# A change to a kernel

A Trainium2 kernel in raw Bass. Each change is traced through the code before it is run; then its result is given, and at the end why.

## The inputs

From the reference program:

~~~python
kernel_name = 'mk_xattn_seq_d2_seqx_r8_e5b3ff'
~~~

The reference program's inputs, by name, type and shape:

~~~text
x: float32 [8, 56, 256]
ctx_2048: float32 [8, 1500, 256]
mask_BxS2_bf1: bool [8, 1500]
L0_xattn_ln1_scale: float32 [256]
L0_xattn_ln1_offset: float32 [256]
L0_xattn_wq1: float32 [256, 2048]
L0_xattn_bq1: float32 [2048]
L0_xattn_wk1: float32 [256, 2048]
L0_xattn_bk1: float32 [2048]
L0_xattn_wv1: float32 [256, 2048]
L0_xattn_bv1: float32 [2048]
L0_xattn_wo1: float32 [2048, 256]
L0_xattn_bo1: float32 [256]
L0_xattn_bias_k1: float32 [1, 1, 16, 128]
L0_xattn_bias_v1: float32 [1, 1, 16, 128]
L0_xattn_ln2_scale: float32 [256]
L0_xattn_ln2_offset: float32 [256]
L0_xattn_wq2: float32 [256, 2048]
L0_xattn_bq2: float32 [2048]
L0_xattn_wk2: float32 [256, 2048]
L0_xattn_bk2: float32 [2048]
L0_xattn_wv2: float32 [256, 2048]
L0_xattn_bv2: float32 [2048]
L0_xattn_wo2: float32 [2048, 256]
L0_xattn_bo2: float32 [256]
L0_xattn_bias_k2: float32 [1, 1, 16, 128]
L0_xattn_bias_v2: float32 [1, 1, 16, 128]
L0_xattn_ln_mlp_scale: float32 [256]
L0_xattn_ln_mlp_offset: float32 [256]
L0_xattn_w_fc1: float32 [256, 1024]
L0_xattn_b_fc1: float32 [1024]
L0_xattn_w_fc2: float32 [1024, 256]
L0_xattn_b_fc2: float32 [256]
L1_xattn_Wq: float32 [256, 256]
L1_xattn_Wk: float32 [256, 256]
L1_xattn_Wv: float32 [256, 256]
L1_xattn_Wo: float32 [256, 256]
L1_xattn_ln_gamma: float32 [256]
L1_xattn_ln_beta: float32 [256]
L1_xattn_gate: float32 [1]
~~~

## The kernel

This version passes the check below. Parts that the changes do not touch are left out, as marked.

~~~python
from contextlib import ExitStack
import concourse.bass as bass
from concourse import mybir
ALU = mybir.AluOpType
ACT = mybir.ActivationFunctionType
F32 = mybir.dt.float32
F16 = mybir.dt.float16
BF16 = mybir.dt.bfloat16
U8 = mybir.dt.uint8
AX_X = mybir.AxisListType.X
B, Q, D, T, H, F = 8, 56, 256, 1500, 16, 1024
P = 128
DC = D // P
NQ = B * Q
R = H * Q
RT = R // P
NT = -(-T // P)
TC = NT * P
# ... lines 19 to 21 left out
NB = 3
# ... lines 23 to 28 left out
KA = D // H
HW = 4
NW = H // HW
WR = HW * Q
WC = HW * KA
# ... lines 34 to 39 left out
JP = NT // PIECES
# ... lines 41 to 43 left out
UNIT = 2 * D
EPS = 1e-5
QK_SCALE = KD ** -0.5 / W_SCALE ** 2
PROB_SCALE = 4096.0
UP = 2.0 ** 14
LAG = 2
# ... lines 50 to 55 stand in the diff
OFF = [sum(SPAN[:w]) for w in range(NW + 1)]
FIRST_TILE = [(w + 1) * WR // P - (1 if (w + 1) * WR % P == 0 else 0) for w in range(NW)]
LAST_WINDOW = [ws[-1] for ws in WINDOWS]
STEP = OFF[1] + WR - BASE[1]
assert all(OFF[w] + w * WR - BASE[w] == w * STEP for w in range(NW))
# ... lines 61 to 71 left out
def build(nc, x_t, ctx_nat, ctx_t, ctx_p, mask, pack, vrows, gate, wq, wk, wv, wo, wkv2, wq2, wo2, w1, w2, scratch, out):
    es = ExitStack()
    with es:
        def sb(name, shape, dt=F32):
            return es.enter_context(nc.sbuf_tensor(name, shape, dt))
        def sem(name):
            return es.enter_context(nc.semaphore(name))
# ... lines 79 to 89 left out
        at = 2 * NT * UNIT // 2
# ... lines 91 to 115 left out
        probT = arena.bitcast(F16).rearrange("p (x r) -> p x r", x=2 * NT)
        prob = sb("prob", [P, 2, T + 4])
        WSL = DC * HPC * P
        at = 4 * WSL
# ... lines 120 to 122 left out
        at = 4 * WSL
# ... lines 124 to 135 left out
        xT = sb("xT", [P, DC, NQ])
# ... lines 137 to 153 left out
        rsc = sb("rsc", [P, 4, 2])
# ... lines 155 to 160 left out
        at = 2 * NW * STEP
        qhl = flat[:, at:at + NW * NQ].bitcast(F16).rearrange("p (w s n) -> p w s n", w=NW, s=2)
# ... lines 163 to 165 left out
        aph = flat[:, at:at + 2 * TC].bitcast(F16).rearrange("p (i n) -> p i n", i=2)
# ... lines 167 to 169 left out
        wqa = spare[:, 2 * DC * UNIT:4 * DC * UNIT].bitcast(F32).rearrange("p (c w e) -> p c w e", c=DC, w=NW)
# ... lines 171 to 176 left out
        SC = es.enter_context(nc.psum_tensor("SC", [P, 6 * 512], F32))
        S = [SC[:, i * 512:(i + 1) * 512] for i in range(NB)]
        TB = [SC[:, i * 512:(i + 1) * 512] for i in (3, 4)]
        M = SC[:, 5 * 512:6 * 512]
        PV = [es.enter_context(nc.psum_tensor(f"PV{i}", [P, 512], F32)) for i in range(2)]
# ... lines 182 to 201 left out
        as_max = sem("as_max")
        as_exp = sem("as_exp")
        as_inv = sem("as_inv")
        as_scale = sem("as_scale")
        aph_hi = sem("aph_hi")
        aph_lo = sem("aph_lo")
        apth_full = [sem(f"apth_full{k}") for k in range(2)]
        aptl_full = [sem(f"aptl_full{k}") for k in range(2)]
        apv_done = sem("apv_done")
# ... lines 211 to 214 left out
        ew_mm = sem("ew_mm")
        y_ready = sem("y_ready")
        in_pack = sem("in_pack")
        w_full = [sem(f"w_full{k}") for k in range(4)]
        stage_full = [sem(f"stage_full{k}") for k in range(4)]
        stage_free = sem("stage_free")
        mask_full = sem("mask_full")
        mask_ready = sem("mask_ready")
        const_ready = sem("const_ready")
        bkd_ready = sem("bkd_ready")
        bvd_ready = sem("bvd_ready")
        bvm_ready = sem("bvm_ready")
        mean_ready = sem("mean_ready")
        xc_ready = sem("xc_ready")
# ... lines 229 to 245 left out
        m_lo = sem("m_lo")
# ... lines 247 to 249 left out
        aq_mm = sem("aq_mm")
        aq_hi = sem("aq_hi")
        aq_lo = sem("aq_lo")
# ... lines 253 to 326 left out
        FIRST_MLP_UNIT = 8
        MLP_UNITS = [9, 10, 11, 12, 13, 14, 15]
        PRE_UNITS = NT + 4
        SLOT_UNITS = [(4, 5), (6,), (7, 8), (9, 10), (11,), (NT, NT + 1), (NT + 2, NT + 3)]
# ... lines 331 to 333 left out
        def slot_units(y):
            b, s = divmod(y, RT)
            return [NT * (b + 1) + j for j in SLOT_UNITS[s] if 0 <= y and NT * (b + 1) + j < NT * B]
        def at_slot(table, y):
            b, s = divmod(y, RT)
            if s not in table:
                return None
# ... lines 341 to 346 stand in the diff
        def unit_out(n, half):
            v, k = n % VSLOTS * UNIT, (VSLOTS + n % KSLOTS) * UNIT
            both = core16[:, v:v + 2 * (k - v)].rearrange("p (i n) -> p i n", i=2)[:, :, 0:UNIT]
            return both.rearrange("p i (h s d) -> p i h s d", h=H, s=2)[:, :, :, half, :]
        def unit_in(bank):
            return bank.rearrange("p (i h d) -> p i h d", i=2, h=H)
# ... lines 353 to 370 stand in the diff
        @block.sync
        def _(sp):
            def weights(lo, hi):
                for n in range(lo, hi):
# ... lines 375 to 400 left out
            def token_row(l, b):
                g = B * l + b
                if g > 1:
                    sp.wait_ge(score_ready, 3 * RT * (g - 1))
                sp.wait_ge(tok_ready, l + 1)
                for n in range(4):
                    part, i = divmod(n, 2)
                    sp.dma_start(tokrow[n:n + 1, b % 2, :].rearrange("p (h q) -> p h q", h=H),
                                 tok_hl[part * H:(part + 1) * H, i, b * Q:(b + 1) * Q]).then_inc(tokrow_full[b % 2], 16)
            def mask_load(b):
                if b > 0:
                    sp.wait_ge(mask_ready, b)
                sp.dma_start(mask8[:, :], mask[b:b + 1, :].broadcast_to([P, T])).then_inc(mask_full, 16)
            def turn_probs(t):
# ... lines 415 to 418 left out
                sp.dma_start_transpose(pT[:, i, 0:NT, :], ph[:, i, 0:TC]).then_inc(pth_full[i], 16)
                sp.wait_ge(ph_lo, t + 1)
                sp.dma_start_transpose(pT[:, i, NT:2 * NT, :], ph[:, i, TC:2 * TC]).then_inc(ptl_full[i], 16)
# ... lines 422 to 427 left out
            def loads(g, s):
# ... lines 429 to 435 left out
                if g == 2 * B - 1 and s == 3:
                    sp.wait_ge(pv_done, RT * g)
                    sp.dma_start(kvraw, wkv2.rearrange("p (c e) -> p c e", c=DC)).then_inc(in_kv, 16)
            def turn_keys(g):
                b, k = divmod(g, PIECES)
                sp.wait_ge(m_lo, 3 * g + 3)
                if b >= 2:
                    sp.wait_ge(as_score, RT * (b - 1))
# ... lines 444 to 446 left out
            def turn_audio(y):
                b, s = divmod(y, RT)
                i = y % 2
                sp.wait_ge(aph_hi, y + 1)
                if b > 0:
                    sp.wait_ge(apv_done, NW * (b - 1) + LAST_WINDOW[s] + 1)
                sp.dma_start_transpose(probT[:, 0:NT, s * P:(s + 1) * P], aph[:, i, 0:TC]).then_inc(apth_full[i], 16)
                sp.wait_ge(aph_lo, y + 1)
                sp.dma_start_transpose(probT[:, NT:2 * NT, s * P:(s + 1) * P], aph[:, i, TC:2 * TC])\
                    .then_inc(aptl_full[i], 16)
# ... lines 457 to 482 left out
            sp.dma_start(xT[:, :, :], x_t).then_inc(in_x, 16)
# ... lines 484 to 499 left out
            mask_load(0)
            sp.dma_start(wqa.rearrange("p c w e -> p (c w e)"), wq2).then_inc(in_qo, 16)
            sp.dma_start(woa.rearrange("p w e -> p (w e)"), wo2).then_inc(in_qo, 16)
# ... lines 503 to 513 stand in the diff
                if s == 1 and b + 1 < B:
                    mask_load(b + 1)
            for c in range(DC):
                sp.wait_ge(y_ready, c + 1)
                sp.dma_start(out[:, c, 0:EARLY], xT[:, c, 0:EARLY]).then_inc(out_done, 16)
            for c in range(DC):
                sp.wait_ge(y_ready, DC + c + 1)
                sp.dma_start(out[:, c, EARLY:NQ], xT[:, c, EARLY:NQ]).then_inc(out_done, 16)
            sp.wait_ge(out_done, 2 * 16 * DC)
        @block.gpsimd
        def _(pool):
# ... lines 525 to 552 left out
            def split(g, natural):
                l, b = divmod(g, B)
                par = g % 2
                if g >= 2:
                    if natural:
                        pool.wait_ge(pv_done, RT * (g - 1))
                    else:
                        pool.wait_ge(score_ready, 3 * RT * (g - 1))
                for k in range(PIECES):
# ... lines 562 to 564 left out
                    if natural:
                        src = stageN[:, k, :, :]
                        hi, lo = (nat[:, par, i, k * JP:(k + 1) * JP, :] for i in range(2))
                    else:
                        w = T * DC // PIECES
                        src = stageT[:, k, :]
                        hi, lo = (ctxT[:, par, i, k * w // T, (k * w) % T:(k * w) % T + w] for i in range(2))
# ... lines 572 to 575 left out
                    nc.gpsimd.tensor_tensor(lo, src, hi, ALU.subtract).then_inc(stage_free, 1)
            link(nc.gpsimd.memset(hm[:, :], 1.0))
            link(nc.gpsimd.affine_select(out=hm[:, :], in_=hm[:, :], compare_op=ALU.is_ge, fill=0.0, base=0,
                                         pattern=[[-2 * KA, HW]], channel_multiplier=1))
            nc.gpsimd.affine_select(out=hm[:, :], in_=hm[:, :], compare_op=ALU.is_ge, fill=0.0, base=2 * KA - 1,
                                    pattern=[[2 * KA, HW]], channel_multiplier=-1).then_inc(const_ready, 1)
            def split_audio(b, k):
                if b == 0:
                    pool.wait_ge(score_ready, 3 * RT * (2 * B - 1))
                else:
                    pool.wait_ge(m_mm, NT * (b - 1) + JP * (k + 1))
                pool.wait_ge(stage_full[k], 16 * slot_uses(2, b, False))
                if b >= 2:
                    between_tiles(RT * (b - 2) + 2 + k)
                hi, lo = (ctxA[:, i, k, :, :].rearrange("p c t -> p (c t)") for i in range(2))
                nc.gpsimd.tensor_copy(hi, stage[:, k, :]).then_inc(ta_hi, 1)
                pool.wait_ge(ta_hi, PIECES * b + k + 1)
                nc.gpsimd.tensor_tensor(lo, stage[:, k, :], hi, ALU.subtract).then_inc(stage_free, 1)
# ... lines 594 to 599 stand in the diff
                    between_tiles(RT * (b - 1) + h // 2)
                    ins = nc.gpsimd.tensor_scalar(rows[:, :, :, h * Q:(h + 1) * Q], q, hm[:, h:h + 1], None, ALU.mult)
                ins.then_inc(qbd_ready, 1)
            def between_tiles(y):
                pool.wait_ge(aph_lo, max(1, y))
            def spread_values(l):
# ... lines 606 to 608 left out
                for h in range(0, H, HPC):
                    ins = nc.gpsimd.tensor_tensor(bvm[:, h:h + HPC, :], bvd16[:, l, :].unsqueeze(1).broadcast_to([P, HPC, P]),
                                                  onehot[:, h:h + HPC].unsqueeze(2).broadcast_to([P, HPC, P]), ALU.mult)
# ... lines 612 to 629 left out
        def _(pe):
            def mm(o, a, c, start, stop, skip=False):
                return nc.tensor.matmul(o, a, c, start=start, stop=stop, skip_group_check=skip)
# ... lines 633 to 661 left out
            def weights_in(n, half=1):
                pe.wait_ge(w_lo, 2 * n + half + 1)
# ... lines 664 to 679 left out
            def query_projection(l):
                def query(h):
                    if h == 0:
                        if l > 0:
                            pe.wait_ge(q_lo, H * l - 1)
                        first_product(TB[0][:, 0:NQ], l, W_Q[l], KD).then_inc(q_mm, 1)
# ... lines 686 to 753 left out
            def weigh(l, x):
# ... lines 755 to 767 left out
                for j in range(NT):
                    w = width(j)
                    ins = mm(PV[i][:, 0:D], pT[0:w, i, NT + j, :], nat[0:w, par, 0, j, :], False, j == NT - 1)
                ins.then_inc(pv_done, 1)
            def attention(l):
                for x in range(1, TILES + LAG):
                    if x < TILES:
                        scores(l, x)
                    if x == TILES + LAG - 1:
                        pe.wait_ge(ptok_done, TILES * (l + 1))
                        nc.tensor.transpose(TB[0][0:TILES, 0:P], ptokc[:, :], ident[:, :]).then_inc(tok_turned, 1)
# ... lines 779 to 783 left out
            def unit(n, y):
                b, j = divmod(n, NT)
                k = j // JP
                if j % JP == 0:
# ... lines 788 to 798 stand in the diff
                for d in range(DC):
                    for ai, wi in PASSES:
                        ins = mm(unit_bank(n, y), ctxA[:, ai, k, d, j % JP * P:(j % JP + 1) * P], wkv[:, wi, d, :],
                                 i == 0, i == 3 * DC - 1)
                        i += 1
                ins.then_inc(m_mm, 1)
            def audio_scores(y):
                b, s = divmod(y, RT)
# ... lines 807 to 816 stand in the diff
                    o = SC[:, at:at + 512].rearrange("p (j t) -> p j t", t=P)
                    n, last = 0, 2 * len(WINDOWS[s]) - 1
                    for w in WINDOWS[s]:
                        r0 = OFF[w] + s * P - BASE[w]
                        for i in range(2):
                            ins = mm(o, qbd[:, b % 2, i, r0:r0 + P], kst[:, b % 2, c * TPB:(c + 1) * TPB, w, :],
                                     n == 0, n == last)
                            n += 1
                ins.then_inc(as_score, 1)
            def audio_average(b, w):
                n = NW * b + w
# ... lines 828 to 847 stand in the diff
                        audio_average(*at_slot(SLOT_WINDOWS, y))
                    for n in slot_units(y)[1:]:
                        unit(n, y)
                    if y == RT * B:
                        for m in range(DC):
# ... lines 853 to 858 stand in the diff
            def head(l, h):
                last = RT * (B - 1) + ((h + 1) * Q - 1) // P
                for i in range(2):
# ... lines 862 to 868 left out
                for c in range(DC):
                    w = weights_in(W_O[l] + h // HPC * 2, c).rearrange("p s (c n) -> p s c n", c=DC)
                    mm3(o, lambda i: w[:, i, c, j * KD:(j + 1) * KD], lambda i: qs16[:, :, i, c, h * Q:(h + 1) * Q],
                        c == 0, False)
            def output_projection(l):
                def token_value(h):
# ... lines 875 to 877 left out
                    mm(head_bank(h)[:, 0:NQ], bvm[:, h, :], ptok16, False, True).then_inc(ah_mm, 1)
# ... lines 879 to 892 left out
                for h in range(H):
# ... lines 894 to 905 left out
                    if l == 1 and h == H - 2:
                        pe.wait_ge(kv_centred, DC)
                        pe.wait_ge(wv2_ready, 1)
                        for w in range(NW):
                            for c in range(DC):
                                ins = mm(TB[0][:, w:w + 1], wv2[:, c, w * P:(w + 1) * P], col("beta", c), c == 0, c == DC - 1)
# ... lines 912 to 915 left out
            def mlp():
                def hidden(f):
# ... lines 918 to 921 left out
                    if f == 0:
                        first_product(TB[0][:, 0:NQ], 2, W_M, P).then_inc(f1_mm, 1)
                        return
                    for c in range(DC):
                        ins = mm3(TB[f % 2][:, 0:NQ], lambda i: w[:, i, c, j * P:(j + 1) * P],
                                  lambda i: hT[:, i, c, :], c == 0, c == DC - 1)
                    ins.then_inc(f1_mm, 1)
# ... lines 929 to 934 stand in the diff
                        if f == FC - 1 and c == 0:
                            ins.then_inc(f2_half, 1)
                    ins.then_inc(f2_mm, 1)
                hidden(0)
                hidden(1)
                unit(FIRST_MLP_UNIT, None)
# ... lines 941 to 954 left out
            query_projection(1)
            attention(1)
            output_projection(1)
# ... lines 958 to 969 stand in the diff
                pe.wait_ge(attn_ready, NW * (B - 1) + w + 1)
                for m in range(DC):
                    ins = mm((M, S[0])[m][:, 0:Q], woa[:, w, m * P:(m + 1) * P], attnT[:, w, EARLY:NQ], w == 0, w == NW - 1)
                    if w == NW - 1:
                        ins.then_inc(aw_mm, 1)
        @block.scalar
        def _(act):
# ... lines 977 to 995 left out
            def weights_high(i):
# ... lines 997 to 1001 left out
                nc.scalar.activation(hi, raw, ACT.Copy, scale=W_SCALE).then_inc(w_hi, 1)
            def query_projection(l):
                for h in range(H + 1):
# ... lines 1005 to 1016 left out
                    if h > 0:
                        for c in range(DC):
# ... lines 1019 to 1021 left out
                            nc.scalar.activation(o, key_bank(h - 1, c)[:, 0:NQ].rearrange("p (b q) -> p b q", b=B),
                                                 ACT.Copy, scale=QK_SCALE).then_inc(qp_hi, 1)
# ... lines 1024 to 1033 left out
            def probs_high(t):
# ... lines 1035 to 1038 left out
                nc.scalar.activation(ph[:, i, 0:T], prob[:, i, 0:T], ACT.Copy, scale=UP).then_inc(ph_hi, 1)
            def average_high(t):
# ... lines 1041 to 1045 left out
                nc.scalar.activation(av[:, i, 0:D], PV[i][:, 0:D], ACT.Copy, scale=rsc[:, t % 4, 1:2]).then_inc(av_hi, 1)
            def attention(l):
                for x in range(TILES + LAG + 1):
# ... lines 1049 to 1060 left out
                    if x == TILES + LAG - 1:
                        act.wait_ge(tok_turned, l + 1)
                        nc.scalar.activation(tokT, TB[0][0:TILES, 0:P], ACT.Copy).then_inc(tok_moved, 1)
# ... lines 1064 to 1067 left out
            def unit_high(n, y):
# ... lines 1069 to 1072 left out
                if n >= VSLOTS:
                    act.wait_ge(apv_done, NW * ((n - VSLOTS) // NT + 1))
                nc.scalar.activation(unit_out(n, 0), unit_in(unit_bank(n, y)), ACT.Copy, scale=rstd[:, n:n + 1])\
                    .then_inc(m_hi, 1)
            def audio_exponentiate(y):
                i = y % 2
# ... lines 1079 to 1084 stand in the diff
                if y >= 2:
                    act.wait_ge(apth_full[i], 16 * (y // 2))
                nc.scalar.activation(aph[:, i, 0:T], prob[:, i, 0:T], ACT.Copy, scale=rsc[:, y % 4, 1:2]).then_inc(aph_hi, 1)
            def pick_average(b, w):
                n = NW * b + w
                act.wait_ge(apv_done, n + 1)
                for h in range(HW):
                    own = slice(2 * KA * h, 2 * KA * (h + 1))
                    ins = nc.scalar.activation(attnT[own, w, b * Q:(b + 1) * Q], PV[w % 2][own, h * Q:(h + 1) * Q],
                                               ACT.Identity, scale=1.0 / PROB_SCALE, bias=vbias[own, w:w + 1])
                ins.then_inc(attn_ready, 1)
            def mask_row(b, par):
                act.wait_ge(mask_full, 16 * b + 16)
                nc.scalar.activation(maskb[:, par, :], mask8[:, :], ACT.Copy, accum_out=anym[:, 0:1])\
                    .then_inc(mask_sum, 1)
            def mask_addend(b, par):
# ... lines 1101 to 1117 stand in the diff
                        mask_row(b + 1, (b + 1) % 2)
                    if s == 5 and b + 1 < B:
                        mask_addend(b + 1, (b + 1) % 2)
            def output_projection(l):
                act.wait_ge(tok_in, 48 * (l + 1))
                nc.scalar.activation(ptok16, ptok, ACT.Copy, scale=TOK_SCALE).then_inc(ptok_hi, 1)
                for h in range(H):
# ... lines 1125 to 1129 left out
                    if l == 1 and h == 2:
                        act.wait_ge(ln_step, 4)
                        nc.scalar.activation(rstd[:, :], stt[:, 0, :], ACT.Sqrt, scale=W_SCALE ** 2, bias=epsc[:, 1:2])\
                            .then_inc(sd_ready, 1)
                    if l == 1 and h == 4:
                        for c in range(DC):
                            act.wait_ge(kv_centred, c + 1)
                            nc.scalar.activation(wkv[:, 0, c, :], kvg[:, c, :], ACT.Copy, scale=W_SCALE).then_inc(kv_hi, 1)
                    if l == 1 and h == H - 1:
                        act.wait_ge(vb_mm, 1)
                        nc.scalar.activation(vbias[:, :], TB[0][:, 0:NW], ACT.Copy, scale=0.5).then_inc(vb_ready, 1)
# ... lines 1141 to 1157 left out
            for f in range(FC):
# ... lines 1159 to 1161 left out
                nc.scalar.activation(hid[:, f % 2, :], TB[f % 2][:, 0:NQ], ACT.Gelu, scale=1.0 / W_SCALE,
                                     bias=col("b_fc1", f)).then_inc(f1_act, 1)
                if f == 1:
                    unit_high(FIRST_MLP_UNIT, None)
# ... lines 1166 to 1169 left out
                if f == 2:
                    mask_row(0, 0)
                if f == 4:
                    mask_addend(0, 0)
# ... lines 1174 to 1183 stand in the diff
            def layer_norm(n, fill=lambda at: None):
                dve.wait_ge(mean_ready, n + 1)
                for c in range(DC):
                    ins = nc.vector.tensor_tensor(xc[:, c, :], xT[:, c, :], S[2][:, 0:NQ], ALU.subtract)
# ... lines 1188 to 1198 left out
                for c in range(DC):
                    nc.vector.scalar_tensor_tensor(xc[:, c, :], xc[:, c, :], col(f"ln_scale{n}", c), rs,
                                                   ALU.mult, ALU.mult).then_inc(xn_ready, 1)
                for c in range(DC):
                    dve.wait_ge(h_hi, DC * n + c + 1)
                    nc.vector.scalar_tensor_tensor(hT[:, 1, c, :], xc[:, c, :], col(f"ln_offset{n}", c),
                                                   hT[:, 0, c, :], ALU.add, ALU.subtract).then_inc(h_ready, 1)
                fill(2)
            def weights_low(i):
                dve.wait_ge(w_hi, i + 1)
                raw, hi, lo = split_of(i)
                nc.vector.scalar_tensor_tensor(lo, raw, W_SCALE, hi, ALU.mult, ALU.subtract).then_inc(w_lo, 1)
            def head_low(h, bank, ready, n, bias, done):
                dve.wait_ge(ready, n)
                nc.vector.scalar_tensor_tensor(hring[:, h % 4, 1, :], bank[:, 0:NQ], bias, hring[:, h % 4, 0, :],
                                               ALU.add, ALU.subtract).then_inc(done, 1)
            def query_projection(l):
                for h in range(H + 1):
# ... lines 1217 to 1220 left out
                    if h == H:
                        dve.wait_ge(tok_hi, l + 1)
                        nc.vector.scalar_tensor_tensor(tok_hl[:, 1, :], M[0:2 * H, 0:NQ], QK_SCALE, tok_hl[:, 0, :],
                                                       ALU.mult, ALU.subtract).then_inc(tok_ready, 1)
                    if h > 0:
                        for c in range(DC):
                            n = DC * (H * l + h - 1) + c
                            dve.wait_ge(qp_hi, n + 1)
                            hi, lo = (qs16[:, :, i, c, (h - 1) * Q:h * Q] for i in range(2))
                            nc.vector.scalar_tensor_tensor(
                                lo, key_bank(h - 1, c)[:, 0:NQ].rearrange("p (b q) -> p b q", b=B), QK_SCALE, hi,
                                ALU.mult, ALU.subtract).then_inc(qp_lo, 1)
# ... lines 1233 to 1236 left out
            def average_low(t):
                i = t % 2
                dve.wait_ge(av_hi, t + 1)
                nc.vector.scalar_tensor_tensor(av[:, i, D:2 * D], PV[i][:, 0:D], rsc[:, t % 4, 1:2], av[:, i, 0:D],
                                               ALU.mult, ALU.subtract).then_inc(av_lo, 1)
# ... lines 1242 to 1254 left out
            def output_projection(l):
                dve.wait_ge(ptok_hi, l + 1)
                r = TOK_ROWS[2]
                nc.vector.scalar_tensor_tensor(ptok16[r:r + H, :], ptok[r:r + H, :], TOK_SCALE, ptok16[r:r + H, :],
                                               ALU.mult, ALU.subtract).then_inc(ptok_ready, 1)
                for h in range(H):
# ... lines 1261 to 1276 left out
                    if l == 1 and h == 2:
                        dve.wait_ge(kv_mean, 1)
                        for c in range(DC):
                            nc.vector.tensor_tensor(kvg[:, c, :], kvg[:, c, :], TB[0], ALU.subtract).then_inc(kv_centred, 1)
                    if l == 1 and h == 5:
                        for c in range(DC):
                            dve.wait_ge(kv_hi, c + 1)
                            nc.vector.scalar_tensor_tensor(wkv[:, 1, c, :], kvg[:, c, :], W_SCALE, wkv[:, 0, c, :],
                                                           ALU.mult, ALU.subtract).then_inc(kv_lo, 1)
                    if h + 6 < 4 * WCH + 4:
                        weights_low(2 * W_O[l] + h + 6)
            def maximum(t, c):
                w = CW + 1 if c == NB - 1 else CW
# ... lines 1290 to 1292 left out
            def audio_minimum(y):
                b, i = y // RT, y % 2
                dve.wait_ge(as_score, y + 1)
                nc.vector.tensor_tensor_reduce(
                    out=prob[:, i, 0:T], in0=scores_of(y), in1=maskb[:, b % 2, :], scale=1.0, scalar=3.0e38,
                    op0=ALU.add, op1=ALU.min, accum_out=mx3[:, i, 0:1]).then_inc(as_max, 1)
            def audio_scale(y):
                dve.wait_ge(as_exp, y + 1)
                nc.vector.reciprocal(rsc[:, y % 4, 0:1], sum3[:, y % 2, 0:1]).then_inc(as_inv, 1)
# ... lines 1302 to 1307 stand in the diff
                if y >= 2:
                    dve.wait_ge(aptl_full[i], 16 * (y // 2))
                nc.vector.scalar_tensor_tensor(aph[:, i, TC:TC + T], prob[:, i, 0:T], rsc[:, y % 4, 1:2], aph[:, i, 0:T],
                                               ALU.mult, ALU.subtract).then_inc(aph_lo, 1)
            def row_maximum(t):
                i = t % 2
                dve.wait_ge(max_part, 3 * t + 3)
                nc.vector.tensor_reduce(nmax[:, i, :], mx3[:, i, 0:NB], AX_X, ALU.max, negate=True)\
                    .then_inc(negmax_ready, 1)
            def total(t):
                dve.wait_ge(exp_done, 3 * t + 3)
                nc.vector.tensor_reduce(rsum[:, t % 2, 0:1], sum3[:, t % 2, 0:NB], AX_X, ALU.add).then_inc(sum_ready, 1)
            def inverse(t):
                dve.wait_ge(sum_ready, t + 1)
                nc.vector.reciprocal(rsc[:, t % 4, 0:1], rsum[:, t % 2, 0:1]).then_inc(rinv_ready, 1)
            def scales(t):
                dve.wait_ge(rinv_ready, t + 1)
                nc.vector.tensor_scalar(rsc[:, t % 4, 1:2], rsc[:, t % 4, 0:1], 1.0 / UP, None, ALU.mult)\
                    .then_inc(scale_ready, 1)
                nc.vector.tensor_tensor(ptokc[:, t % TILES:t % TILES + 1], prob[:, t % 2, T:T + 1], rsc[:, t % 4, 0:1],
                                        ALU.mult).then_inc(ptok_done, 1)
            def probs_low(t):
# ... lines 1330 to 1333 left out
                nc.vector.scalar_tensor_tensor(ph[:, i, TC:TC + T], prob[:, i, 0:T], UP, ph[:, i, 0:T],
                                               ALU.mult, ALU.subtract).then_inc(ph_lo, 1)
            def unit_low(n, y):
                dve.wait_ge(m_hi, n + 1)
                hi, lo, src = unit_out(n, 0), unit_out(n, 1), unit_in(unit_bank(n, y))
# ... lines 1339 to 1341 left out
                ins.then_inc(m_lo, 1)
# ... lines 1343 to 1393 left out
            def add_output(l):
                dve.wait_ge(x_biased, l + 1)
                for c in range(DC):
# ... lines 1397 to 1400 left out
                    nc.vector.scalar_tensor_tensor(xT[:, c, :], PV[c][:, 0:NQ], W_SCALE ** -2, xT[:, c, :],
                                                   ALU.mult, ALU.add).then_inc(x_ready, 1)
            def add_audio(banks, ready, n0, n1):
                dve.wait_ge(tg_ready, 1)
                for c in range(DC):
# ... lines 1406 to 1411 stand in the diff
                    if b < B:
# ... lines 1413 to 1426 stand in the diff
                        mask_term_of(b + 1)
            dve.wait_ge(in_pack, 32)
            for l in range(2):
                a, c = PACK["bias_k", l], PACK["bk", l]
                ins = nc.vector.tensor_tensor(bkd[:, l, :], pk[:, a:a + H], pk[:, c:c + H], ALU.subtract)
            nc.vector.tensor_tensor(bvd[:, :, :], vr[:, :, 0, :], vr[:, :, 1, :], ALU.subtract).then_inc(bd_step, 1)
            dve.wait_ge(bd_step, 1)
            nc.vector.tensor_scalar(bkd16[:, :, 0, :], bkd[:, :, :], W_SCALE, None, ALU.mult)
            nc.vector.tensor_scalar(bvd16[:, :, :], bvd[:, :, :], W_SCALE / TOK_SCALE, None, ALU.mult)\
                .then_inc(bd_step, 1)
            dve.wait_ge(bd_step, 2)
            nc.vector.scalar_tensor_tensor(bkd16[:, :, 1, :], bkd[:, :, :], W_SCALE, bkd16[:, :, 0, :],
                                           ALU.mult, ALU.subtract).then_inc(bkd_ready, 1)
            r = TOK_ROWS[1]
            nc.vector.scalar_tensor_tensor(bvd16[r:r + H, :, :], bvd[r:r + H, :, :], W_SCALE / TOK_SCALE,
                                           bvd16[r:r + H, :, :], ALU.mult, ALU.subtract).then_inc(bvd_ready, 1)
# ... lines 1443 to 1465 left out
            for f in range(FC):
# ... lines 1467 to 1471 left out
                nc.vector.tensor_tensor(hring[:, f % 4, 1, :], hid[:, f % 2, :], hring[:, f % 4, 0, :],
                                        ALU.subtract).then_inc(f1_lo, 1)
                if f == 1:
                    unit_low(FIRST_MLP_UNIT, None)
# ... lines 1476 to 1483 left out
                if f == 5:
                    for w in range(NW):
                        lo, hi = w * WR - BASE[w], (w + 1) * WR - BASE[w]
                        for c0, c1 in ((0, lo), (hi, SPAN[w])):
# ... lines 1488 to 1491 left out
            for c in range(DC):
                if c == 0:
                    dve.wait_ge(f2_half, 1)
                else:
# ... lines 1496 to 1507 stand in the diff
                ins.then_inc(qbd_ready, 1)
            audio_attention()
            add_audio((M, S[0]), aw_mm, EARLY, NQ)
_L0 = "L0_xattn_"
_L1 = "L1_xattn_"
def kernel(**inputs):
# ... lines 1514 to 1517 left out
    by_partition = lambda v: v.reshape(-1, P).T
# ... lines 1519 to 1573 left out
~~~

## The check

Each version is built for the chip and then run in the instruction-level simulator with its race detector on. The run must end, and the outputs must be finite and agree with the reference within bounds. A version can fail by a data race, a semaphore race, a deadlock, NaN or inf, wrong values, a read of memory that it has not written, or a refusal by the build. The simulator fills memory that was never written with NaN and refuses most reads of bytes that still belong to an earlier tile.

## Change 1, to the kernel above

~~~diff
--- before.py
+++ after.py
@@ -50,6 +50,8 @@
 MASKED = 1e30
 FC = F // P
 EARLY = (B - 1) * Q
+LATER = (B - 1) * Q
+ALONE = RT * (B - 1) - 1
 WINDOWS = [sorted({r // WR for r in (s * P, s * P + P - 1)}) for s in range(RT)]
 BASE = [w * WR // P * P for w in range(NW)]
 SPAN = [-(-(w + 1) * WR // P) * P - BASE[w] for w in range(NW)]
@@ -341,6 +343,8 @@
             back, w = table[s]
             return (b + back, w) if 0 <= b + back < B else None
         def unit_bank(n, y):
+            if n < FIRST_MLP_UNIT:
+                return (M, S[1], PV[0][:, :], PV[1][:, :])[n % 4]
             if n < PRE_UNITS:
                 return (M, S[1])[n % 2]
             return (TB + [M])[n % NB]
@@ -353,18 +357,22 @@
         def values(n, w):
             v = n % VSLOTS * UNIT
             return core16[:, v + w * P:v + (w + 1) * P]
+        def score_at(y):
+            return NB * 512 if y >= ALONE and (y - ALONE) % 2 == 0 else 0
         def scores_of(y):
-            return SC[:, 0:T]
+            return SC[:, score_at(y):score_at(y) + T]
         def col(name, c):
             a = PACK[name] + c
             return pk[:, a:a + 1]
         SETS = ((S[0], S[1], S[2]), (TB[0], TB[1], M))
+        QUERY_BANKS = (PV[1], TB[0], TB[1], PV[1])
         def head_bank(h):
             return (S[0], S[1], S[2], TB[1], M)[h % (HEADS_AHEAD + 1)]
         def key_bank(h, c):
             if h == H - 2:
                 return TB[c]
             return PV[c] if h % 2 else S[c]
+        HALVES = ((0, NT // 2 * P), (NT // 2 * P, T))
         def width(c):
             return LAST if c == NT - 1 else P
         block = es.enter_context(nc.Block())
@@ -503,11 +511,22 @@
             weights(W_O[1] + 4, len(chunks))
             for g in range(PIECES):
                 turn_keys(g)
+            def turn_last():
+                y, s, i = RT * B - 1, RT - 1, (RT * B - 1) % 2
+                half = NT // 2
+                sp.wait_ge(apv_done, NW * (B - 2) + LAST_WINDOW[s] + 1)
+                for n, lo in ((0, 0), (1, 0), (0, NT), (1, NT)):
+                    sp.wait_ge(aph_lo if lo else aph_hi, y + n + 1)
+                    j = lo + n * half
+                    sp.dma_start_transpose(probT[:, j:j + half, s * P:(s + 1) * P], aph[:, i, j * P:(j + half) * P])\
+                        .then_inc((aptl_full if lo else apth_full)[i], 16)
             for y in range(RT * B + 1):
                 b, s = divmod(y, RT)
                 if s in SLOT_KEYS and b + 1 < B:
                     turn_keys(PIECES * (b + 1) + SLOT_KEYS[s])
-                if y > 0:
+                if y == RT * B:
+                    turn_last()
+                elif y > 0:
                     turn_audio(y - 1)
                 if s < PIECES and b + 2 < B:
                     piece(2, b + 2, s, False)
@@ -594,6 +613,8 @@
             def spread_queries(b):
                 if b >= 2:
                     pool.wait_ge(as_score, RT * (b - 1))
+                else:
+                    pool.wait_ge(aq_lo, 1 + NW)
                 rows = qbd[:, b % 2, :, :].rearrange("p s (w n) -> p s w n", w=NW)
                 q = qhl[:, :, :, b * Q:(b + 1) * Q].rearrange("p w s q -> p s w q")
                 for h in range(HW):
@@ -788,11 +809,13 @@
                     pe.wait_ge(stage_free, 16 * B + PIECES * b + k + 1)
                 if n == 0:
                     pe.wait_ge(kv_lo, DC)
-                if n < PRE_UNITS and n >= 2:
+                if 4 <= n < FIRST_MLP_UNIT:
+                    pe.wait_ge(m_lo, n - 3)
+                if FIRST_MLP_UNIT <= n < PRE_UNITS:
                     pe.wait_ge(m_lo, n - 1)
                 if n == PRE_UNITS:
                     pe.wait_ge(m_lo, PRE_UNITS)
-                    pe.wait_ge(aq_lo, NW)
+                    pe.wait_ge(aq_lo, 1 + NW)
                 if n >= PRE_UNITS + NB:
                     pe.wait_ge(m_lo, n - 2)
                 i = 0
@@ -807,10 +830,14 @@
                 pe.wait_ge(qbd_ready, WINDOWS[s][-1] + 1 if b == 0 else NW + b)
                 if y == 0:
                     pe.wait_ge(m_lo, PRE_UNITS)
+                elif y < ALONE:
+                    pe.wait_ge(as_max, y)
                 else:
-                    pe.wait_ge(as_max, y)
+                    pe.wait_ge(as_max, y - 1)
+                if y == ALONE:
+                    pe.wait_ge(m_lo, NT * B)
                 for c in range(NB):
-                    at = c * 512
+                    at = score_at(y) + c * 512
                     if s == 0:
                         for k in range(c, c + 2):
                             pe.wait_ge(kt_full[k % 2], 16 * (PIECES // 2 * b + k // 2 + 1))
@@ -828,20 +855,33 @@
                 y = RT * b + FIRST_TILE[w]
                 if n >= 2:
                     pe.wait_ge(attn_ready, n - 1)
+                else:
+                    pe.wait_ge(aq_lo, 1 + NW)
                 if w == 0:
                     pe.wait_ge(m_lo, NT * (b + 1))
                 for i in range(2):
                     for k in range(2):
                         pe.wait_ge((apth_full, aptl_full)[i][k], 16 * ((y + 2 - k) // 2))
+                    if n == NW * B - 1:
+                        pe.wait_ge((apth_full, aptl_full)[i][(RT * B - 1) % 2], 16 * (RT * B // 2 + 1))
                     for j in range(NT):
                         r = width(j)
                         ins = mm(PV[w % 2][:, 0:WR], values(NT * b + j, w)[0:r, :],
                                  probT[0:r, i * NT + j, w * WR:(w + 1) * WR], j == 0 and i == 0, j == NT - 1 and i == 1)
                 ins.then_inc(apv_done, 1)
+            def later_queries():
+                for w in range(NW):
+                    if w == NW - 1:
+                        pe.wait_ge(aq_lo, 2)
+                    for c in range(DC):
+                        ins = mm(QUERY_BANKS[w][:, 0:LATER], wqa[:, c, w, :], xT[:, c, Q:NQ], c == 0, c == DC - 1)
+                    ins.then_inc(aq_mm, 1)
             def audio_attention():
                 for y in range(RT * B + 3):
                     if y < RT * B:
                         audio_scores(y)
+                    if y == 0:
+                        later_queries()
                     for n in slot_units(y)[0:1]:
                         unit(n, y)
                     if at_slot(SLOT_WINDOWS, y):
@@ -853,6 +893,7 @@
                             early_output(m)
             def early_output(m):
                 pe.wait_ge(attn_ready, NW * (B - 1))
+                pe.wait_ge(as_max, RT * B)
                 for w in range(NW):
                     ins = mm(TB[m][:, 0:EARLY], woa[:, w, m * P:(m + 1) * P], attnT[:, w, 0:EARLY], w == 0, w == NW - 1)
                 ins.then_inc(ew_mm, 1)
@@ -929,6 +970,8 @@
                 def out(f):
                     w = weights_in(W_M + f // 4 * 2 + 1).rearrange("p s (j n) -> p s j n", j=4)
                     pe.wait_ge(f1_lo, f + 1)
+                    if f == 0:
+                        pe.wait_ge(m_lo, FIRST_MLP_UNIT)
                     for c in range(DC):
                         ins = mm3(PV[c][:, 0:NQ], lambda i: w[:, i, f % 4, c * P:(c + 1) * P],
                                   lambda i: hring[:, f % 4, i, :], f == 0, f == FC - 1)
@@ -958,12 +1001,11 @@
             layer_norm(2, ln_units)
             mlp()
             pe.wait_ge(in_qo, 32)
-            banks = PV + TB
             for w in range(NW):
                 for c in range(DC):
                     pe.wait_ge(x_ready, 2 * DC + c + 1)
-                    ins = mm(banks[w][:, 0:NQ], wqa[:, c, w, :], xT[:, c, :], c == 0, c == DC - 1)
-                ins.then_inc(aq_mm, 1)
+                    ins = mm(PV[0][:, w * Q:(w + 1) * Q], wqa[:, c, w, :], xT[:, c, 0:Q], c == 0, c == DC - 1)
+            ins.then_inc(aq_mm, 1)
             audio_attention()
             pe.wait_ge(as_max, RT * B)
             for w in range(NW):
@@ -1079,6 +1121,13 @@
                 act.wait_ge(as_max, y + 1)
                 nc.scalar.activation(prob[:, i, 0:T], prob[:, i, 0:T], ACT.Exp, scale=-1.0, bias=mx3[:, i, 0:1],
                                      accum_out=sum3[:, i, 0:1]).then_inc(as_exp, 1)
+            def last_high():
+                y, i = RT * B - 1, (RT * B - 1) % 2
+                act.wait_ge(as_scale, y + 1)
+                act.wait_ge(apth_full[i], 16 * (y // 2))
+                for a, e in HALVES:
+                    nc.scalar.activation(aph[:, i, a:e], prob[:, i, a:e], ACT.Copy, scale=rsc[:, y % 4, 1:2])\
+                        .then_inc(aph_hi, 1)
             def audio_high(y):
                 i = y % 2
                 act.wait_ge(as_scale, y + 1)
@@ -1101,17 +1150,26 @@
                 act.wait_ge(mask_term, 4 * b + 4)
                 nc.scalar.activation(maskb[:, par, :], mask8[:, :], ACT.Identity, scale=-MASKED,
                                      bias=anym[:, 3:4]).then_inc(mask_ready, 1)
+            def later_queries():
+                for w in range(NW):
+                    act.wait_ge(aq_mm, w + 2)
+                    nc.scalar.activation(qhl[:, w, 0, Q:NQ], QUERY_BANKS[w][:, 0:LATER], ACT.Copy, scale=-KA ** -0.5)\
+                        .then_inc(aq_hi, 1)
             def audio_attention():
                 for y in range(RT * B + 4):
                     b, s = divmod(y, RT)
-                    if 0 < y <= RT * B:
+                    if 0 < y < RT * B:
                         audio_high(y - 1)
+                    if y == RT * B:
+                        last_high()
                     for n in slot_units(y - 1)[1:]:
                         unit_high(n, y)
                     if at_slot(SLOT_PICKS, y):
                         pick_average(*at_slot(SLOT_PICKS, y))
                     if b < B:
                         audio_exponentiate(y)
+                    if y == 0:
+                        later_queries()
                     for n in slot_units(y)[0:1]:
                         unit_high(n, y)
                     if s == 3 and b + 1 < B:
@@ -1174,10 +1232,9 @@
             act.wait_ge(in_gate, 16)
             nc.scalar.activation(tg[:, 1:2], tg[:, 0:1], ACT.Tanh).then_inc(tg_ready, 1)
             table(ACT.Exp)
-            banks = PV + TB
-            for w in range(NW):
-                act.wait_ge(aq_mm, w + 1)
-                nc.scalar.activation(qhl[:, w, 0, :], banks[w][:, 0:NQ], ACT.Copy, scale=-KA ** -0.5).then_inc(aq_hi, 1)
+            act.wait_ge(aq_mm, 1)
+            nc.scalar.activation(qhl[:, :, 0, 0:Q], PV[0][:, 0:WR].rearrange("p (w q) -> p w q", w=NW), ACT.Copy,
+                                 scale=-KA ** -0.5).then_inc(aq_hi, 1)
             audio_attention()
         @block.vector
         def _(dve):
@@ -1302,6 +1359,13 @@
                 dve.wait_ge(as_inv, y + 1)
                 nc.vector.tensor_scalar(rsc[:, y % 4, 1:2], rsc[:, y % 4, 0:1], PROB_SCALE, None, ALU.mult)\
                     .then_inc(as_scale, 1)
+            def last_low():
+                y, i = RT * B - 1, (RT * B - 1) % 2
+                dve.wait_ge(aptl_full[i], 16 * (y // 2))
+                for n, (a, e) in enumerate(HALVES):
+                    dve.wait_ge(aph_hi, y + n + 1)
+                    nc.vector.scalar_tensor_tensor(aph[:, i, TC + a:TC + e], prob[:, i, a:e], rsc[:, y % 4, 1:2],
+                                                   aph[:, i, a:e], ALU.mult, ALU.subtract).then_inc(aph_lo, 1)
             def audio_low(y):
                 i = y % 2
                 dve.wait_ge(aph_hi, y + 1)
@@ -1406,6 +1470,11 @@
                     dve.wait_ge(ready, c + 1)
                     nc.vector.scalar_tensor_tensor(xT[:, c, n0:n1], banks[c][:, 0:n1 - n0], tg[:, 1:2], xT[:, c, n0:n1],
                                                    ALU.mult, ALU.add).then_inc(y_ready, 1)
+            def later_queries():
+                for w in range(NW):
+                    dve.wait_ge(aq_hi, w + 2)
+                    nc.vector.scalar_tensor_tensor(qhl[:, w, 1, Q:NQ], QUERY_BANKS[w][:, 0:LATER], -KA ** -0.5,
+                                                   qhl[:, w, 0, Q:NQ], ALU.mult, ALU.subtract).then_inc(aq_lo, 1)
             def audio_attention():
                 for y in range(RT * B + 1):
                     b, s = divmod(y, RT)
@@ -1413,14 +1482,18 @@
                         if s == 0:
                             dve.wait_ge(mask_ready, b + 1)
                         audio_minimum(y)
-                    if 0 < y <= RT * B:
+                    if 0 < y < RT * B:
                         audio_low(y - 1)
+                    if y == RT * B:
+                        last_low()
                     if y == RT * B:
                         add_audio(TB, ew_mm, 0, EARLY)
                     for n in slot_units(y - 1)[1:]:
                         unit_low(n, y)
                     if b < B:
                         audio_scale(y)
+                    if y == 0:
+                        later_queries()
                     for n in slot_units(y)[0:1]:
                         unit_low(n, y)
                     if s == 4 and b + 1 < B:
@@ -1496,12 +1569,11 @@
                     dve.wait_ge(f2_mm, FC)
                 nc.vector.scalar_tensor_tensor(xT[:, c, :], PV[c][:, 0:NQ], 1.0 / W_SCALE, xT[:, c, :],
                                                ALU.mult, ALU.add).then_inc(x_ready, 1)
-            banks = PV + TB
+            dve.wait_ge(aq_hi, 1)
+            nc.vector.scalar_tensor_tensor(qhl[:, :, 1, 0:Q], PV[0][:, 0:WR].rearrange("p (w q) -> p w q", w=NW),
+                                           -KA ** -0.5, qhl[:, :, 0, 0:Q], ALU.mult, ALU.subtract).then_inc(aq_lo, 1)
+            dve.wait_ge(aq_lo, 1)
             for w in range(NW):
-                dve.wait_ge(aq_hi, w + 1)
-                nc.vector.scalar_tensor_tensor(qhl[:, w, 1, :], banks[w][:, 0:NQ], -KA ** -0.5, qhl[:, w, 0, :],
-                                               ALU.mult, ALU.subtract).then_inc(aq_lo, 1)
-                dve.wait_ge(aq_lo, w + 1)
                 for h in range(HW):
                     c0 = OFF[w] + (HW * w + h) * Q - BASE[w]
                     ins = nc.vector.tensor_scalar(qbd[:, 0, :, c0:c0 + Q], qhl[:, w, :, 0:Q], hm[:, h:h + 1], None, ALU.mult)
~~~

### Trace

1. The diff, hunk by hunk.
- Constants: `LATER` = 392, `ALONE` = 7*7-1 = 48.
- `unit_bank`: units 0..7 cycle over M, S[1], PV[0], PV[1].
- `score_at`: at y = 48, 50, 52, 54 the scores go to columns 1536.. (TB[0], TB[1], M). Adds `QUERY_BANKS` and `HALVES` = (0,768), (768,1500).
- SP: `turn_last` makes four half transposes for tile 55.
- Pool: `spread_queries` waits `aq_lo` ≥ 5 for b < 2.
- PE: unit waits, `audio_scores` waits, a `audio_average` last wait, `later_queries`, an `early_output` wait, an `out(0)` wait, and a first query projection of only 56 columns into PV[0].
- ACT and DVE: `last_high`/`last_low`, `later_queries`, and one fused first-query split each.

2. First queries. PE writes `PV[0][:, w*Q:(w+1)*Q]` for w = 0..3, each after `x_ready` ≥ 2*DC+c+1. The c = 0 increment follows DVE's read of PV[0], so the write at c = 0 is safe.
Each window is a closed group (start at c = 0, stop at c = 1). The next start clears written-bits of the bank, not data, as the Trainium skill's PSUM page says. The four groups are sequential, so no partial sum is lost.
`aq_mm` rises once, to 1. ACT waits 1, DVE waits `aq_hi` 1, then `dve.wait_ge(aq_lo, 1)` precedes the qbd products. The 3-D views [P,4,56] match on both sides.

3. Later queries. After `audio_scores(0)` (banks S), PE writes PV[1], TB[0], TB[1], PV[1], making `aq_mm` 2, 3, 4, 5. Could w = 3 overwrite w = 0 while it is read? It waits `aq_lo` ≥ 2, which is the first split plus w = 0. DVE's w = 0 follows `aq_hi` ≥ 2, so both readers are finished.
Earlier users: PV[1] was read before the last `x_ready`, and TB in the MLP feeds `f1_lo`, which precedes f2 and `x_ready`. All counts match: ACT waits w+2 on `aq_mm`, DVE w+2 on `aq_hi`.

4. Can these wait in a circle at y = 0? DVE: minimum(0), then scale(0), which needs `as_exp` 1. ACT: exponentiate(0) needs `as_max` 1, then its later queries. PE reaches them right after `audio_scores(0)`, and its w = 3 needs only DVE's w = 0. Next, PE's unit 16 needs `aq_lo` 5. No edge points back.

5. Late reads of `wqa` and `xT`. `wqa` is in `spare`, whose placement is left out. What could overwrite it that did not before? Transposes into probT start after `aph_hi` ≥ 1, and ACT issues that only at y = 1, after `act.wait_ge(aq_mm, w + 2)` for w = 3. Unit 16 writes values only after `aq_lo` 5. Key transposes for b = 0 were already issued before this point. `xT` is updated again only in `add_audio`. The visible writers come later.

6. Readers of `qhl` columns 56..447. `spread_queries(1)` now waits `aq_lo` ≥ 5. For b ≥ 2, `as_score` ≥ 7 comes from PE work after unit 16's wait of 5. Averages n = 0, 1 also wait 5 before writing PV[0], PV[1]. Covered.

7. Units 0..7. Unit 4 (M) waits `m_lo` ≥ 1, unit 7 (PV[1]) waits 4: each means unit n-4 is read. Unit 8 (M) waits 7, which includes unit 4; unit 9 (S[1]) waits 8, including unit 5; unit 15 waits 14, including 13. `out(0)` waits 8 before writing PV.
Unit 2 has no own wait for PV[0]. Its earlier reader is `add_output(1)`, which gives `x_ready`. The calls lie inside `layer_norm(2, ln_units)`, and its PE body is left out, so the exact point is unseen; a layer norm needs xT, hence `x_ready`, but the place of its fills is not printed.

8. Alternating score banks. y = 48 writes banks 3..5 with `as_max` ≥ 47 and `m_lo` ≥ 96. Unit 95 is the single unit of s = 4, b = 6, at y = 46, so DVE produces the 96th increment before its minimum(48): no hang.
y = 49 writes banks 0..2 after `as_max` ≥ 48, so tile 47 is read. y = 50 waits 49, so tile 48 is read. y = 55 waits 54, so tile 53 is read. `scores_of(48)` is columns 1536:3036 of 3072, and PE uses the same `score_at`.
`early_output` overwrites TB, last read as tile 54; it now waits 56. The final (M, S[0]) also follows `as_max` 56.

9. Last tile, i = 1. `last_high` waits `as_scale` 56 and `apth_full[1]` ≥ 432 (27 tiles). It raises `aph_hi` to 56 and 57. `last_low` waits `aptl_full[1]` ≥ 432, then 56 and 57 for each half; `aph_lo` becomes 56, 57. `turn_last` has offsets j = 0, 6, 12, 18, with 768 columns from j*128: 0, 768, 1536, 2304. TC = 1536 matches the low base. The pad 1500..1535 is untouched, as for other tiles.
Each transpose waits for its half: for n = 1, 57. Early halves overlap later writes only at disjoint columns. The probT free wait, `apv_done` ≥ 28, equals `turn_audio(55)`'s value.

10. Counts at PE. n = 31: y = 55, waits k = 0: 16*28, k = 1: 16*28, then 16*29. Parity-1 tiles 1..55 give 28 transposes plus one extra: 464, exact. n = 30 has y = 54, k = 1: 27, already complete before tile 55's highs. Hence no early release of data.
Is the 448 wait a semaphore race? The two halves of tile 55 share `apth_full[1]` and can be in flight together, so 448 can be met by a mix of both. The Trainium skill's DMA page warns of precisely this sharing. Nothing is read after 448 alone: `pe.wait_ge(..., 16 * (RT * B // 2 + 1))` comes before the matmuls, so the data is ordered. Whether the detector objects to the redundant 448 wait stays open.
A comparison: the keys of pieces 0 and 2 are issued on `kt_full[0]`, and `audio_scores(0)` waits 16, then 32, with no printed wait for piece 0 between them; lines 444 to 446 are unseen.

11. End of the kernel. DVE at y = 56 does `last_low`, then `add_audio(TB, ew_mm, ...)`; PE's `early_output` needs `attn_ready` 28 from ACT picks of b = 6. ACT's `last_high` depends on DVE's scale(55) and on `apth_full[1]` ≥ 432. No cycle is visible.

12. Weighing. Values, banks and counts agree throughout the printed lines. The riskiest new data access is PE's average n = 31 over the half-transposed probT, closed by the 464 waits. The remaining risks are the ambiguous 448 wait, which would be a semaphore race, and the unseen placement of units 2 and 3 on PV. Neither is shown to fail, so a pass is the forecast.

Verdict before the run: it passes the check (chance of passing: 69 in 100).

### Result

The version failed with a semaphore race.

~~~text
SemaphoreRace: PE (I-13361) waits for semaphore $126 apth_full1 >= 448, which can be met by SP (I-1739) (incremented it to 448) and also by SP (I-1741) (incremented it to 464): on hardware the wait may pass after either.
~~~

## Trying a fix

Step 10 found this fault and left it open. SP's I-1739 and I-1741 are tile 55's two high halves, raising `apth_full1` to 448 and 464 unordered; PE's redundant 448 wait accepts either. The same line would fault on `aptl_full[1]`. Only the 464 wait should stand.

~~~diff
--- before.py
+++ after.py
@@ -862,7 +862,6 @@
                 for i in range(2):
                     for k in range(2):
-                        pe.wait_ge((apth_full, aptl_full)[i][k], 16 * ((y + 2 - k) // 2))
-                    if n == NW * B - 1:
-                        pe.wait_ge((apth_full, aptl_full)[i][(RT * B - 1) % 2], 16 * (RT * B // 2 + 1))
+                        halved = n == NW * B - 1 and k == (RT * B - 1) % 2
+                        pe.wait_ge((apth_full, aptl_full)[i][k], 16 * ((y + 2 - k) // 2 + (1 if halved else 0)))
                     for j in range(NT):
                         r = width(j)
~~~

For n = 31 and k = 1 both semaphores are awaited only at 16 * 29 = 464, which needs both halves; k = 0 keeps 448, its full total. The 432 wait of n = 30 stays safe, because `last_high` and `last_low` wait for 432 before tile 55's transposes. No count changes. The remaining risk is a hidden second fault, chiefly units 2 and 3 on PV, whose fill points are not printed. Chance of passing: 84 in 100.

The patched version passed the check.

The pass confirms that the ambiguous 448 wait was the fault and that no second one lay behind it in this check; it was not run on a chip. PE's matmuls for n = 31 started after 464 before as well, so the patch removes the wait that the check refused and leaves the order of the data as it was. It gives up no overlap and no part of the change. The `aptl_full[1]` half was not tested alone.

## Why change 1 failed

The rule that decides is that a wait must not be satisfiable by either of two increments that nothing orders. The message states it, and the Trainium skill's DMA page agrees: DMAs in flight on one semaphore can fill a count early.

A chip would not be harmed here: PE also waited for the full sum before its matmuls. Before the change each tile had one high transpose, and ACT's `apth_full[i]` wait held back the next.

The trace in hindsight. Step 10 failed at the verdict, not at the arithmetic. It wrote "Whether the detector objects to the redundant 448 wait stays open". Data safety at 464 was allowed to excuse an ambiguous wait, although the check lists a semaphore race separately from a data race. That separate entry and the warning that the step itself cited pointed to a failure before the run.

The `kt_full` comparison in the same step was no counterexample, since the trace had not shown that completion order was missing there. A fairer printed comparison is `in_qo`: two loads, and the printed PE wait is for the full sum, `pe.wait_ge(in_qo, 32)`. Step 12's "Neither is shown to fail" does not hold for the 448 wait. Its other worry, units 2 and 3 on PV, was not reported; those lines are the same in the patched version, which passed.

To carry over. When a change splits one DMA into several on the same semaphore, look for any remaining wait at an intermediate count while the parts can be in flight together. A later wait for the full sum protects the data but does not remove the semaphore race.
